# A change to a kernel

A Trainium2 kernel in Tile for eight cores. Each change is traced through the code before it is run; then its result is given, and at the end why.

## The inputs

From the reference program:

~~~python
kernel_name = 'mk_seq_postln_d1_jaxref_r4_5cb9ad'
_drawn_inputs = setup_float32
def setup_float32(seed: int=0):
    np.random.seed(seed)
    _w = jnp.asarray
    def _L0_attn_setup():
        import jax, jax.numpy as jnp
        import numpy as np
        B, S, E, H = (2, 512, 256, 16)
        D = E // H
        key = jax.random.key(0)
        ks = jax.random.split(key, 8)
        hidden_states = jax.random.normal(ks[0], (B, S, E), dtype=jnp.float32)
        Wq = jax.random.normal(ks[1], (E, E), dtype=jnp.float32) * 0.02
        Wk = jax.random.normal(ks[2], (E, E), dtype=jnp.float32) * 0.02
        Wv = jax.random.normal(ks[3], (E, E), dtype=jnp.float32) * 0.02
        bq = jnp.zeros((E,), jnp.float32)
        bk = jnp.zeros((E,), jnp.float32)
        bv = jnp.zeros((E,), jnp.float32)
        eye = jnp.eye(E, dtype=jnp.float32)
        Wfq = eye + jax.random.normal(ks[4], (E, E), dtype=jnp.float32) * 0.02
        Wfk = eye + jax.random.normal(ks[5], (E, E), dtype=jnp.float32) * 0.02
        bfq = jnp.zeros((E,), jnp.float32)
        bfk = jnp.zeros((E,), jnp.float32)
        return dict(hidden_states=hidden_states, Wq=Wq, bq=bq, Wk=Wk, bk=bk, Wv=Wv, bv=bv, Wfq=Wfq, bfq=bfq, Wfk=Wfk, bfk=bfk)
    _L0_attn_in = _L0_attn_setup()
    def _L0_ffn_setup():
        import jax, jax.numpy as jnp
        import numpy as np
        B, S, D, T = (4, 1024, 256, 8)
        key = jax.random.key(0)
        k1, k2, k3, k4 = jax.random.split(key, 4)
        x = jax.random.normal(k1, (B, S, D), dtype=jnp.float32)
        tile_sigs = jax.random.normal(k2, (T, D), dtype=jnp.float32)
        bound = 1.0 / np.sqrt(D)
        W = jax.random.uniform(k3, (T, D, D), minval=-bound, maxval=bound, dtype=jnp.float32)
        b = jax.random.uniform(k4, (T, D), minval=-bound, maxval=bound, dtype=jnp.float32)
        return {'x': x, 'tile_sigs': tile_sigs, 'W': W, 'b': b}
    _L0_ffn_in = _L0_ffn_setup()
    _d = {'L0_attn_hidden_states': _L0_attn_in['hidden_states'], 'L0_attn_Wq': _L0_attn_in['Wq'], 'L0_attn_bq': _L0_attn_in['bq'], 'L0_attn_Wk': _L0_attn_in['Wk'], 'L0_attn_bk': _L0_attn_in['bk'], 'L0_attn_Wv': _L0_attn_in['Wv'], 'L0_attn_bv': _L0_attn_in['bv'], 'L0_attn_Wfq': _L0_attn_in['Wfq'], 'L0_attn_bfq': _L0_attn_in['bfq'], 'L0_attn_Wfk': _L0_attn_in['Wfk'], 'L0_attn_bfk': _L0_attn_in['bfk'], 'L0_ffn_tile_sigs': _L0_ffn_in['tile_sigs'], 'L0_ffn_W': _L0_ffn_in['W'], 'L0_ffn_b': _L0_ffn_in['b']}
    _x0 = _d['L0_attn_hidden_states']
    _d['L0_attn_hidden_states'] = jax.random.normal(jax.random.fold_in(jax.random.key(0), 1), (4, 1024, 256), dtype=_x0.dtype)
    del _x0
    return _d
def setup_float32(seed=0):
    import zlib
    import numpy as np
    out = dict(_drawn_inputs(seed))
    spreads = {'L0_attn_bq': (0.0, 0.8),
     'L0_attn_bk': (0.0, 0.723),
     'L0_attn_bv': (0.0, 0.1),
     'L0_attn_bfq': (0.0, 0.414),
     'L0_attn_bfk': (0.0, 0.8)}
    factors = {'L0_attn_Wq': 3.13, 'L0_attn_Wfq': 3.15}
    for name, (base, spread) in spreads.items():
        noise = np.random.default_rng([zlib.crc32(name.encode()), seed]).standard_normal(out[name].shape)
        drawn = base * np.exp(spread * noise) if base else spread * noise
        out[name] = jnp.asarray(drawn.astype(out[name].dtype))
    for name, factor in factors.items():
        out[name] = (out[name] * factor).astype(out[name].dtype)
    return out
def setup_inputs():
    return {k: jnp.asarray(v).astype(jnp.bfloat16) for k, v in setup_float32(0).items()}
~~~

## The kernel

This version passes the check below.

~~~python
from contextlib import ExitStack
import concourse.bass as bass
from concourse import mybir
from concourse.libnrt import PhysicalAddress, logical_to_physical_core_id
from concourse.replica_groups import get_dma_mask_from_physical
ACT = mybir.ActivationFunctionType
ALU = mybir.AluOpType
AX = mybir.AxisListType
ET = mybir.EngineType
F32 = mybir.dt.float32
BF = mybir.dt.bfloat16
U32 = mybir.dt.uint32
EPS = 1e-5
PSUM = bass.MemoryType.PSUM
GROUPS = [list(range(8))]
def input_shard_spec():
    return {"L0_attn_hidden_states": (("core_a", "core_b"), "hbm", None)}
def kernel(tc, ins, outs):
    nc = tc.nc
    x_d = ins["L0_attn_hidden_states"]
    out_d = outs[0]
    pe, dve, act, pool = nc.tensor, nc.vector, nc.scalar, nc.gpsimd
    with (
        tc.tile_pool(name="const", bufs=1) as cp,
        tc.tile_pool(name="small", bufs=4) as sp,
        tc.tile_pool(name="xmp", bufs=4) as xp,
        tc.tile_pool(name="ps", bufs=4, space=PSUM) as ps,
        ExitStack() as es,
    ):
        def bank(tag, shape, dt=F32):
            return ps.tile(shape, dt, name=tag)
        wfk = cp.tile([128, 2, 256], BF, name="wfk")
        wk = cp.tile([128, 2, 256], BF, name="wk")
        x = cp.tile([128, 4, 256], BF, name="x")
        wv = cp.tile([128, 2, 256], BF, name="wv")
        wfq = cp.tile([128, 2, 256], BF, name="wfq")
        wq = cp.tile([128, 2, 256], BF, name="wq")
        wx = cp.tile([128, 8, 2, 256], BF, name="wx")
        bcol = cp.tile([128, 2, 2], BF, name="bcol")
        browk = cp.tile([1, 256], BF, name="browk")
        browq = cp.tile([128, 256], BF, name="browq")
        sig = cp.tile([128, 256], BF, name="sig")
        bx = cp.tile([128, 256], BF, name="bx")
        every = cp.tile([128, 8, 4, 256], BF, name="every")
        kvx = cp.tile([128, 2, 136], BF, name="kvx")
        ident = cp.tile([128, 128], BF, name="ident")
        ones = cp.tile([128, 256], BF, name="ones")
        biask = cp.tile([128, 256], BF, name="biask")
        biasq = cp.tile([128, 256], BF, name="biasq")
        biasv = cp.tile([128, 256], BF, name="biasv")
        sel = cp.tile([128, 256], BF, name="sel")
        dve.memset(ones[:], 1.0)
        dve.memset(sig[:], 0.0)
        dve.memset(browq[:], 0.0)
        dve.memset(biasv[:], 0.0)
        dve.memset(biask[:], 0.0)
        dve.memset(bx[:], 0.0)
        dve.memset(biasq[:], 0.0)
        dve.memset(sel[:], 0.0)
        dve.memset(sel[:, 64:65], 1.0)
        dve.memset(sel[:, 96:97], 1.0)
        rm = lambda n: ins[n][:, :].rearrange("(o p) m -> p o m", p=128)
        cm = lambda n: ins[n][:, :].rearrange("(p c) e -> p c e", c=2)
        xv = x_d[:, :, :].flatten().rearrange("(p j f) -> p j f", p=128, j=4)
        with tc.manual_schedule(engines={ET.Pool, ET.SP}):
            pool.memset(ident[:], 0.0)
            pool.affine_select(out=ident[:], in_=ident[:], compare_op=ALU.not_equal, fill=1.0, base=0, pattern=[[-1, 128]], channel_multiplier=1)
            pool.dma_start(out=browk[:], in_=ins["L0_attn_bfk"][:].unsqueeze(0))
            pool.dma_start(out=browq[0:1, :], in_=ins["L0_attn_bfq"][:].unsqueeze(0))
            pool.dma_start(out=bcol[:, :, 1], in_=ins["L0_attn_bq"][:].rearrange("(p c) -> p c", c=2))
            nc.scalar.preload_act_table_set("natural_log_exp_and_others")
            nc.sync.dma_start(out=wfk[:], in_=rm("L0_attn_Wfk"))
            nc.scalar.dma_start(out=x[:, 0:2], in_=xv[:, 0:2])
            nc.sync.dma_start(out=wk[:], in_=cm("L0_attn_Wk"))
            nc.scalar.dma_start(out=bcol[:, :, 0], in_=ins["L0_attn_bk"][:].rearrange("(p c) -> p c", c=2))
            nc.sync.dma_start(out=wv[:], in_=rm("L0_attn_Wv"))
            nc.scalar.dma_start(out=x[:, 2:4], in_=xv[:, 2:4])
            nc.sync.dma_start(out=wfq[:], in_=rm("L0_attn_Wfq"))
            nc.sync.dma_start(out=wq[:], in_=cm("L0_attn_Wq"))
            pool.dma_start(out=biasv[0:1, :], in_=ins["L0_attn_bv"][:].unsqueeze(0))
            pool.dma_start(out=sig[0:8, :], in_=ins["L0_ffn_tile_sigs"][:, :])
            pool.dma_start(out=bx[0:8, :], in_=ins["L0_ffn_b"][:, :])
            pool.dma_start(out=bx[32:40, :], in_=ins["L0_ffn_b"][:, :])
            for h in range(4):
                nc.sync.dma_start(
                    out=wx[:, 2 * h : 2 * h + 2], in_=ins["L0_ffn_W"][2 * h : 2 * h + 2, :, :].rearrange("t (c p) e -> p t c e", p=128)
                )
        cc = es.enter_context(tc.collective(replica_groups=GROUPS, shared_outs=[kvx[:], every[:]], sems=6))
        bm = cp.tile([128, 136], BF, name="bm")
        pool.memset(bm[:], 1.0)
        bmv = bm[:, 0:128].rearrange("p (h d) -> p h d", d=16)
        bm8 = bm[:, 128:136]
        pool.affine_select(out=bm8, in_=bm8, compare_op=ALU.is_ge, fill=0.0, base=0, pattern=[[-16, 8]], channel_multiplier=1)
        pool.affine_select(out=bm8, in_=bm8, compare_op=ALU.is_ge, fill=0.0, base=15, pattern=[[16, 8]], channel_multiplier=-1)
        pool.affine_select(out=bmv, in_=bmv, compare_op=ALU.is_ge, fill=0.0, base=0, pattern=[[-16, 8], [0, 16]], channel_multiplier=1)
        pool.affine_select(out=bmv, in_=bmv, compare_op=ALU.is_ge, fill=0.0, base=15, pattern=[[16, 8], [0, 16]], channel_multiplier=-1)
        iota8 = cp.tile([128, 8], F32, name="iota8")
        pool.iota(iota8[:], pattern=[[1, 8]], base=0, channel_multiplier=0, allow_small_or_imprecise_dtypes=True)
        ohp = cp.tile([128, 2, 128], BF, name="ohp")
        pool.memset(ohp[:], 0.0)
        inv256 = cp.tile([128, 1], BF, name="inv256")
        cen0 = cp.tile([128, 128], BF, name="cen0")
        cen1 = cp.tile([128, 128], BF, name="cen1")
        xT = cp.tile([128, 2, 512], BF, name="xT")
        wfkT = cp.tile([128, 2, 256], BF, name="wfkT")
        wfqT = cp.tile([128, 2, 256], BF, name="wfqT")
        rhsk = cp.tile([128, 2, 512], BF, name="rhsk")
        rhsq = cp.tile([128, 2, 256], BF, name="rhsq")
        ek = cp.tile([128, 4, 256], BF, name="ek")
        va = cp.tile([128, 4, 2, 136], BF, name="va")
        kvo = cp.tile([128, 2, 136], BF, name="kvo")
        eq = cp.tile([128, 4, 256], BF, name="eq")
        qT = cp.tile([128, 2, 512], BF, name="qT")
        sgn = cp.tile([128, 256], BF, name="sgn")
        sgnT = cp.tile([128, 2, 8], BF, name="sgnT")
        sgnc = cp.tile([128, 2, 9], BF, name="sgnc")
        attn = cp.tile([128, 4, 256], BF, name="attn")
        hT = cp.tile([128, 4, 2, 128], BF, name="hT")
        attnT = cp.tile([128, 2, 512], BF, name="attnT")
        bx1 = cp.tile([128, 256], BF, name="bx1")
        it = cp.tile([128, 8, 128], BF, name="it")
        bxs = cp.tile([128, 2, 256], BF, name="bxs")
        sq = cp.tile([128, 4, 2, 128], BF, name="sq")
        idxB = cp.tile([128, 512], BF, name="idxB")
        mk = cp.tile([128, 8, 512], BF, name="mk")
        oh = cp.tile([128, 2, 128], BF, name="oh")
        z = cp.tile([128, 4, 256], BF, name="z")
        cen = [cen0, cen1]
        def js(j):
            return slice(j * 128, (j + 1) * 128)
        def wT(tags, src, strided):
            split = len(tags) == 2
            p = [bank(t, [128, 256], BF) for t in tags] if split else bank(tags, [128, 2, 256], BF)
            for c in range(2):
                for o in range(2):
                    blk = src[:, o, bass.DynSlice(c, 128, 2)] if strided else src[:, o, js(c)]
                    pe.transpose(p[c][:, js(o)] if split else p[:, c, js(o)], blk, ident[:])
            return p
        def product(tags, w, wfT):
            split = len(tags) == 2
            p = [bank(t, [128, 256]) for t in tags] if split else bank(tags, [128, 2, 256])
            for i in range(2):
                for c in range(2):
                    pe.matmul(p[i][:] if split else p[:, i, :], w[:, c, js(i)], wfT[:, c, :], start=c == 0, stop=c == 1)
            return p
        def x_T(tag, h):
            p = bank(tag, [128, 2, 256], BF)
            for j in range(2):
                for c in range(2):
                    pe.transpose(p[:, c, js(j)], x[:, 2 * h + j, js(c)], ident[:])
            return p
        pk, nmk, zk, rz, pv_ = [None] * 4, [None] * 4, [None] * 4, [None] * 4, [None] * 4
        def k_mm(tag, j):
            pk[j] = bank(tag, [128, 256])
            for c in range(2):
                pe.matmul(pk[j][:], xT[:, c, js(j)], rhsk[:, c, 0:256], start=c == 0, stop=False)
            pe.matmul(pk[j][:], ones[:, 0:128], biask[:], start=False, stop=True)
        def v_mm(tag, *tiles):
            p = bank(tag, [128, len(tiles), 256])
            for i, j in enumerate(tiles):
                pv_[j] = p[:, i]
                for c in range(2):
                    pe.matmul(pv_[j], xT[:, c, js(j)], rhsk[:, c, 256:512], start=c == 0, stop=False)
                pe.matmul(pv_[j], ones[:, 0:128], biasv[:], start=False, stop=True)
        def k_max(j):
            nmk[j] = sp.tile([128, 1], F32, name="nmk")
            dve.tensor_reduce(nmk[j][:], pk[j][:], AX.X, ALU.max, negate=True)
        def k_exp(j):
            zk[j] = sp.tile([128, 1], F32, name="zk")
            act.activation(ek[:, j, :], pk[j][:], ACT.Exp, bias=nmk[j][:], accum_out=zk[j][:])
        def k_rz(j):
            rz[j] = sp.tile([128, 1], F32, name="rz")
            dve.reciprocal(rz[j][:], zk[j][:])
            pool.tensor_copy(va[:, j, :, 128:136], rz[j][:].unsqueeze(2).to_broadcast([128, 2, 8]))
        def v_scale(j):
            src = pv_[j].rearrange("p (g d) -> p g d", g=2)
            if j < 3:
                dve.tensor_scalar(va[:, j, :, 0:128], src, rz[j][:], None, ALU.mult)
            else:
                act.activation(va[:, j, :, 0:128], src, ACT.Copy, scale=rz[j][:])
        def kv_mm(kv, j):
            for g in range(2):
                pe.matmul(kv[:, g, :], ek[:, j, js(g)], va[:, j, g, :], start=j == 0 and g == 0, stop=j == 3 and g == 1)
        pq, nmq = [None] * 4, [None] * 4
        def q_mm(tag, j):
            pq[j] = bank(tag, [128, 256])
            for c in range(2):
                pe.matmul(pq[j][:], xT[:, c, js(j)], rhsq[:, c, :], start=c == 0, stop=False)
            pe.matmul(pq[j][:], ones[:, 0:128], biasq[:], start=False, stop=True)
        def q_max(j):
            nmq[j] = sp.tile([128, 1], F32, name="nmq")
            dve.tensor_reduce(nmq[j][:], pq[j][:], AX.X, ALU.max, negate=True)
        def q_exp(j):
            act.activation(eq[:, j, :], pq[j][:], ACT.Exp, bias=nmq[j][:])
        def q_T(j, eng):
            p = bank("b", [128, 2, 128], BF)
            for g in range(2):
                pe.transpose(p[:, g, :], eq[:, j, js(g)], ident[:])
            if eng == "v":
                dve.tensor_copy(qT[:, :, js(j)], p[:])
            else:
                act.copy(qT[:, :, js(j)], p[:])
        cx, hb = [None] * 4, [None] * 4
        def ctx(j, src):
            if src is kvo:
                cx[j] = bank("c", [128, 512])
            for g in range(2):
                pe.matmul(cx[j][:, 136 * g : 136 * g + 136], qT[:, g, js(j)], src[:, g, :], start=src is kvo and g == 0, stop=src is kvx and g == 1)
        def h_x(j):
            hb[j] = bank("b", [128, 2, 128])
            for c in range(2):
                pe.matmul(hb[j][:, c, :], x[:, j, js(c)], ident[:], start=c == 0, stop=False)
        def h_attn(j):
            for c in range(2):
                pe.matmul(hb[j][:, c, :], attn[:, j, js(c)], ident[:], start=False, stop=c == 1)
        def h_out(j):
            act.copy(hT[:, j], hb[j][:])
        def scores_x(j):
            for c in range(2):
                pe.matmul(cx[j][:, 272:281], xT[:, c, js(j)], sgnc[:, c, :], start=c == 0, stop=False)
        def scores_attn(j):
            for c in range(2):
                pe.matmul(cx[j][:, 272:281], attnT[:, c, js(j)], sgnc[:, c, :], start=False, stop=c == 1)
        def colsum(p, src, lo, hi):
            pe.matmul(p[:], ident[:], src[:], start=True, stop=False)
            for t in range(lo, hi):
                for c in range(2):
                    pe.matmul(p[:], sel[:, 56 - t : 184 - t], wx[:, t, c, :], start=False, stop=t == hi - 1 and c == 1)
        aT = [None] * 4
        def attn_T(j):
            aT[j] = bank("b", [128, 2, 128], BF)
            for c in range(2):
                pe.transpose(aT[j][:, c, :], attn[:, j, js(c)], ident[:])
        def attn_evac(j):
            act.copy(attnT[:, :, js(j)], aT[j][:])
        rds = [None] * 4
        def attn_den(j):
            rds[j] = sp.tile([128, 2, 8], F32, name="rd")
            dve.reciprocal(rds[j][:], cx[j][:, 0:272].rearrange("p (g n) -> p g n", g=2)[:, :, 128:136])
        def attn_out(j):
            dve.tensor_tensor(
                attn[:, j, :].rearrange("p (g h d) -> p g h d", g=2, d=16),
                cx[j][:, 0:272].rearrange("p (g n) -> p g n", g=2)[:, :, 0:128].rearrange("p g (h d) -> p g h d", d=16),
                rds[j][:].unsqueeze(3).to_broadcast([128, 2, 8, 16]),
                ALU.mult,
            )
        mxs, mis, dis, stds, e2s, oh8s, vbs, lvs, nvs, nmu = ([None] * 4 for _ in range(10))
        def r_max(j):
            mxs[j] = sp.tile([128, 8], F32, name="mx")
            dve.max(mxs[j][:], cx[j][:, 272:280])
        def r_idx(j):
            mis[j] = sp.tile([128, 8], U32, name="mi")
            dve.max_index(mis[j][:], mxs[j][:], cx[j][:, 272:280])
        def r_mean(j):
            if j % 2 == 0:
                nmu[j // 2] = sp.tile([128, 2], F32, name="nmu")
            dve.tensor_scalar(nmu[j // 2][:, j % 2 : j % 2 + 1], cx[j][:, 280:281], -1.0, None, ALU.mult)
        def r_diag(j):
            dis[j] = sp.tile([128, 1], BF, name="di")
            dve.tensor_copy(dis[j][:], mis[j][:, 0:1])
        def r_out(j):
            pi = bank("b", [128, 128])
            pe.matmul(pi[:], dis[j][:].to_broadcast([128, 128]), ident[:], start=True, stop=True)
            act.copy(idxB[:, js(j)], pi[:])
        def std(j):
            act.activation(sq[:, j], hT[:, j], ACT.Square)
        def std_mm(h):
            vbs[h] = bank("b", [128, 2])
            for jj in range(2):
                for c in range(2):
                    pe.matmul(vbs[h][:, jj : jj + 1], sq[:, 2 * h + jj, c], inv256[:], start=c == 0, stop=c == 1)
        def std_var(h):
            ms = sp.tile([128, 2], F32, name="ms")
            dve.tensor_tensor(ms[:], nmu[h][:], nmu[h][:], ALU.mult)
            nv = sp.tile([128, 2], F32, name="nv")
            dve.tensor_tensor(nv[:], ms[:], vbs[h][:], ALU.subtract)
            nvs[h] = sp.tile([128, 2], F32, name="nvs")
            dve.tensor_scalar(nvs[h][:], nv[:], 0.0, EPS, ALU.min, ALU.subtract)
        def std_ln(h):
            lvs[h] = sp.tile([128, 2], F32, name="lvB")
            act.activation(lvs[h][:], nvs[h][:], ACT.Ln, scale=-1.0)
        def std_out(h):
            stds[h] = sp.tile([128, 2], F32, name="std")
            act.activation(stds[h][:], lvs[h][:], ACT.Exp, scale=0.5)
        def idx_f(j):
            oh8s[j] = sp.tile([128, 1], F32, name="idxf")
            pool.tensor_copy(oh8s[j][:], mis[j][:, 0:1])
        def onehot(j):
            h, k = j // 2, j % 2
            for i, v in enumerate((stds[h], nmu[h])):
                pool.tensor_scalar(ohp[:, h, 32 * k + 8 * i : 32 * k + 8 * i + 8], iota8[:], oh8s[j][:], v[:, k : k + 1], ALU.is_equal, ALU.mult)
        def eps2(h):
            e2s[h] = sp.tile([128, 2], F32, name="e2")
            dve.tensor_scalar(e2s[h][:], nvs[h][:], -EPS, None, ALU.mult)
        def onehot_T(h):
            p = bank("b", [128, 128], BF)
            pe.transpose(p[:], ohp[:, h], ident[:])
            act.copy(oh[:, h], p[:])
        def mask(j, t0, t1):
            n = t1 - t0
            dve.tensor_tensor(mk[:, t0:t1, js(j)], idxB[:, js(j)].unsqueeze(1).to_broadcast([128, n, 128]), it[:, t0:t1, :], ALU.is_equal)
        def masked(j, t, n):
            xm = xp.tile([128, n, 2, 128], BF, name=f"xm{n}", bufs=2 if n == 2 else 4)
            dve.tensor_tensor(
                xm[:],
                hT[:, j].unsqueeze(1).to_broadcast([128, n, 2, 128]),
                mk[:, t : t + n, js(j)].unsqueeze(2).to_broadcast([128, n, 2, 128]),
                ALU.mult,
            )
            return j, t, n, xm
        pz = [None] * 4
        def ffn_begin(j):
            pz[j] = bank("c", [128, 256])
            for c in range(2):
                pe.matmul(pz[j][:, js(c)], hT[:, j, c], ident[:], start=c == 0, stop=False)
        def ffn_expert(j, t, n, xm, lo=0, hi=None):
            for k in range(lo, n if hi is None else hi):
                for c in range(2):
                    pe.matmul(pz[j][:], xm[:, k, c], wx[:, t + k, c, :], start=False, stop=False)
        def ffn_end(j):
            pe.matmul(pz[j][:], oh[:, j // 2], bxs[:, j % 2], start=False, stop=True)
        sts, mvs, nms, rss = [None] * 4, [None] * 4, [None] * 4, [None] * 4
        def ln2_st(j):
            sts[j] = sp.tile([128, 6], F32, name="st2")
            dve.bn_stats(sts[j][:], pz[j][:])
        def ln2_aggr(j):
            mvs[j] = sp.tile([128, 2], F32, name="mv2")
            dve.bn_aggr(mvs[j][:], sts[j][:])
        def ln2_neg(j):
            nms[j] = sp.tile([128, 1], F32, name="nm2")
            dve.tensor_scalar(nms[j][:], mvs[j][:, 0:1], -1.0, None, ALU.mult)
        def ln2_rstd(j):
            lv = sp.tile([128, 1], F32, name="lv")
            act.activation(lv[:], mvs[j][:, 1:2], ACT.Ln, bias=e2s[j // 2][:, j % 2 : j % 2 + 1])
            rss[j] = sp.tile([128, 1], F32, name="rs2")
            act.activation(rss[j][:], lv[:], ACT.Exp, scale=-0.5)
        def ln2_out(j):
            if j >= 2:
                dve.tensor_scalar(z[:, j], pz[j][:], mvs[j][:, 0:1], rss[j][:], ALU.subtract, ALU.mult)
            else:
                nmr = sp.tile([128, 1], F32, name="nmr")
                act.activation(nmr[:], nms[j][:], ACT.Copy, scale=rss[j][:])
                act.activation(z[:, j], pz[j][:], ACT.Identity, scale=rss[j][:], bias=nmr[:])
        def mask_pool(j, t0, t1):
            for t in range(t0, t1):
                pool.tensor_scalar(mk[:, t, js(j)], idxB[:, js(j)], float(t), None, ALU.is_equal)
        out_v = out_d[:, :, :].flatten().rearrange("(r p j f) -> p r j f", r=8, p=128, j=4)
        with tc.manual_schedule(engines={ET.PE, ET.DVE, ET.Activation, ET.Pool}):
            dve.memset(inv256[:], 1.0 / 256)
            dve.memset(cen1[:], -1.0 / 256)
            dve.memset(sgnc[:, :, 8:9], 1.0 / 256)
            dve.memset(bxs[:], 0.0)
            dve.tensor_tensor(cen0[:], ident[:], cen1[:], ALU.add)
            junk = bank("c", [128, 512])
            for _ in range(8):
                pe.matmul(junk[:, 0:256], ones[:, 0:128], ones[:], start=True, stop=True)
            p = wT("bb", wfk, True)
            dve.tensor_copy(wfkT[:, 0], p[0][:])
            act.copy(wfkT[:, 1], p[1][:])
            px = x_T("c", 0)
            dve.tensor_copy(xT[:, :, 0:256], px[:])
            p = product("bb", wk, wfkT)
            dve.tensor_copy(rhsk[:, 0, 0:256], p[0][:])
            act.copy(rhsk[:, 1, 0:256], p[1][:])
            pb = bank("c", [128, 256])
            for c in range(2):
                pe.matmul(pb[:], bcol[:, c, 0:1].to_broadcast([128, 128]), wfkT[:, c, :], start=c == 0, stop=c == 1)
            dve.tensor_tensor(biask[0:1, :], pb[0:1, :], browk[:], ALU.add)
            pvt = wT("c", wv, False)
            act.copy(rhsk[:, :, 256:512], pvt[:])
            px = x_T("b", 1)
            dve.tensor_copy(xT[:, :, 256:512], px[:])
            pwq = wT("c", wfq, True)
            act.copy(wfqT[:], pwq[:])
            k_mm("b", 0)
            k_mm("c", 1)
            k_mm("b", 2)
            k_mm("c", 3)
            for j in range(4):
                k_max(j)
                k_exp(j)
            v_mm("b", 0, 1)
            pqw = product("c", wq, wfqT)
            v_mm("b", 2)
            v_mm("c", 3)
            k_rz(0)
            k_rz(1)
            v_scale(0)
            k_rz(2)
            v_scale(1)
            k_rz(3)
            v_scale(2)
            act.copy(rhsq[:], pqw[:])
            v_scale(3)
            pqb = bank("c", [128, 256])
            pe.matmul(pqb[:], ones[:, 0:128], browq[:], start=True, stop=False)
            for c in range(2):
                pe.matmul(pqb[:], bcol[:, c, 1:2].to_broadcast([128, 128]), wfqT[:, c, :], start=False, stop=c == 1)
            act.copy(biasq[0:1, :], pqb[0:1, :])
            act.sign(sgn[:], sig[:])
            P1 = bank("b", [128, 256])
            colsum(P1, bx, 0, 4)
            pgs = bank("b", [128, 2, 8])
            pg = bank("b", [128, 2, 8])
            kv = bank("b", [128, 2, 136])
            for j in range(4):
                kv_mm(kv, j)
            for c in range(2):
                pe.matmul(pgs[:, c, :], sgn[:, js(c)], ident[:, 0:8], start=True, stop=True)
            for j in range(4):
                q_mm("c", j)
            dve.tensor_tensor(kvo[:], kv[:], bm[:].unsqueeze(1).to_broadcast([128, 2, 136]), ALU.mult)
            dve.tensor_copy(sgnT[:], pgs[:])
            act.copy(bx1[:], P1[:])
            s_kv = cc.sems[5]
            for arm in tc.SwitchCoreId([ET.Pool], n=128):
                me = arm.logical % 8
                peer = logical_to_physical_core_id(arm.logical - me + (me ^ 1), arm.node_id_4)
                pa = PhysicalAddress.from_phys(peer, node_id=arm.node_id_4)
                mask_ = get_dma_mask_from_physical(arm.pa.phys, peer)
                cc.remote_dma(kvx[:], kvo[:], remote_sem=s_kv, pid=pa.pnc, routing_id=pa.rid, dma_engine_mask=mask_)
            cc.wait_inc(s_kv, 16, acquire=[kvx[:]])
            pool.tensor_copy(it[:], iota8[:].unsqueeze(2).to_broadcast([128, 8, 128]))
            for c in range(2):
                for i in range(2):
                    pe.matmul(pg[:, c, :], cen[c ^ i][:], sgnT[:, i, :], start=i == 0, stop=i == 1)
            for j in range(3):
                q_max(j)
                q_exp(j)
            q_T(0, "v")
            dve.tensor_copy(sgnc[:, :, 0:8], pg[:])
            q_max(3)
            q_exp(3)
            q_T(1, "v")
            ctx(0, kvo)
            ctx(1, kvo)
            ctx(0, kvx)
            scores_x(0)
            ctx(1, kvx)
            scores_x(1)
            q_T(2, "a")
            q_T(3, "a")
            attn_den(0)
            attn_out(0)
            attn_den(1)
            attn_out(1)
            P2 = bank("b", [128, 256])
            colsum(P2, bx1, 4, 8)
            attn_T(0)
            h_x(0)
            attn_evac(0)
            for k in range(2):
                act.copy(bxs[32 * k : 32 * k + 32, k, :], P2[32 * k : 32 * k + 32, :])
            h_attn(0)
            ctx(2, kvo)
            ctx(2, kvx)
            scores_x(2)
            scores_attn(0)
            attn_T(1)
            h_x(1)
            h_attn(1)
            attn_evac(1)
            h_out(0)
            ctx(3, kvo)
            ctx(3, kvx)
            scores_x(3)
            scores_attn(1)
            r_max(0)
            attn_den(2)
            r_idx(0)
            r_diag(0)
            r_mean(0)
            attn_den(3)
            attn_out(2)
            r_max(1)
            r_idx(1)
            r_diag(1)
            r_mean(1)
            r_out(0)
            ffn_begin(0)
            attn_T(2)
            h_x(2)
            h_attn(2)
            h_out(1)
            attn_evac(2)
            r_out(1)
            mask_pool(0, 6, 8)
            mask(0, 0, 2)
            m = masked(0, 0, 2)
            ffn_expert(*m)
            mask(0, 2, 6)
            m = masked(0, 2, 2)
            attn_out(3)
            scores_attn(2)
            attn_T(3)
            h_x(3)
            h_attn(3)
            attn_evac(3)
            h_out(2)
            std(0)
            idx_f(0)
            idx_f(1)
            mask_pool(1, 4, 8)
            ffn_expert(*m)
            m = masked(0, 4, 4)
            scores_attn(3)
            r_max(2)
            std(1)
            h_out(3)
            ffn_expert(*m)
            r_idx(2)
            r_diag(2)
            r_mean(2)
            mask(1, 0, 4)
            m = masked(1, 0, 4)
            std_mm(0)
            std_var(0)
            std_ln(0)
            r_out(2)
            std_out(0)
            std(2)
            ffn_begin(1)
            ffn_expert(*m)
            r_max(3)
            r_idx(3)
            r_diag(3)
            r_mean(3)
            m = masked(1, 4, 4)
            eps2(0)
            onehot(0)
            onehot(1)
            mask_pool(2, 6, 8)
            r_out(3)
            onehot_T(0)
            std(3)
            mask(2, 0, 4)
            ffn_expert(*m)
            m = masked(2, 0, 4)
            ffn_end(0)
            std_mm(1)
            std_var(1)
            std_ln(1)
            std_out(1)
            ffn_begin(2)
            mask(2, 4, 6)
            for j in (2, 3):
                idx_f(j)
                onehot(j)
            ffn_expert(*m)
            m = masked(2, 4, 4)
            ffn_end(1)
            ffn_expert(*m, 0, 3)
            mask(3, 0, 4)
            ln2_st(0)
            mask(3, 4, 8)
            ln2_aggr(0)
            ln2_rstd(0)
            ln2_neg(0)
            onehot_T(1)
            ffn_expert(*m, 3, 4)
            ln2_out(0)
            m = masked(3, 0, 4)
            ffn_begin(3)
            ffn_expert(*m, 0, 1)
            ffn_end(2)
            ffn_expert(*m, 1, 4)
            ln2_st(1)
            eps2(1)
            ln2_aggr(1)
            ln2_rstd(1)
            m = masked(3, 4, 4)
            ln2_neg(1)
            ln2_out(1)
            ffn_expert(*m)
            ffn_end(3)
            ln2_st(2)
            ln2_aggr(2)
            ln2_rstd(2)
            ln2_out(2)
            ln2_st(3)
            ln2_aggr(3)
            ln2_rstd(3)
            ln2_out(3)
            pieces = [(0, 128, 0), (0, 128, 1), (0, 128, 2), (0, 64, 3), (64, 128, 3)]
            for arm in tc.SwitchCoreId([ET.Pool, ET.SP], n=128):
                me = arm.logical % 8
                base = arm.logical - me
                phys = [logical_to_physical_core_id(base + r, arm.node_id_4) for r in range(8)]
                if me:
                    pa = PhysicalAddress.from_phys(phys[0], node_id=arm.node_id_4)
                    mask_ = get_dma_mask_from_physical(phys[me], phys[0])
                    for i, (lo, hi, j) in enumerate(pieces):
                        cc.remote_dma(every[lo:hi, me, j], z[lo:hi, j], remote_sem=cc.sems[i], pid=pa.pnc, routing_id=pa.rid, dma_engine_mask=mask_)
                else:
                    inc = sum(bin(get_dma_mask_from_physical(phys[r], phys[0])).count("1") for r in range(1, 8))
                    for i, (lo, hi, j) in enumerate(pieces):
                        cc.wait_inc(cc.sems[i], inc, acquire=[every[lo:hi, 1:8, j]])
                        if lo == 0:
                            nc.sync.dma_start(out=out_v[:, 0, j], in_=z[:, j])
                        nc.sync.dma_start(out=out_v[lo:hi, 1:8, j], in_=every[lo:hi, 1:8, j])
~~~

## The check

Each version is built for the chip and then run in the instruction-level simulator with its race detector on. The run must end, and the outputs must be finite and agree with the reference within bounds. A version can fail by a data race, a semaphore race, a deadlock, NaN or inf, wrong values, a read of memory that it has not written, or a refusal by the build. The simulator fills memory that was never written with NaN and refuses most reads of bytes that still belong to an earlier tile. Tile gives a tile its slot at its first write; tiles of one tag take their slots in the order in which the code first writes them, while other ready work may be reordered; a deadlock over slots is found when the kernel is built.

## Change 1, to the kernel above

~~~diff
--- before.py
+++ after.py
@@ -48,7 +48,6 @@
         biask = cp.tile([128, 256], BF, name="biask")
         biasq = cp.tile([128, 256], BF, name="biasq")
         biasv = cp.tile([128, 256], BF, name="biasv")
-        sel = cp.tile([128, 256], BF, name="sel")
         dve.memset(ones[:], 1.0)
         dve.memset(sig[:], 0.0)
         dve.memset(browq[:], 0.0)
@@ -56,9 +55,6 @@
         dve.memset(biask[:], 0.0)
         dve.memset(bx[:], 0.0)
         dve.memset(biasq[:], 0.0)
-        dve.memset(sel[:], 0.0)
-        dve.memset(sel[:, 64:65], 1.0)
-        dve.memset(sel[:, 96:97], 1.0)
         rm = lambda n: ins[n][:, :].rearrange("(o p) m -> p o m", p=128)
         cm = lambda n: ins[n][:, :].rearrange("(p c) e -> p c e", c=2)
         xv = x_d[:, :, :].flatten().rearrange("(p j f) -> p j f", p=128, j=4)
@@ -117,7 +113,7 @@
         attn = cp.tile([128, 4, 256], BF, name="attn")
         hT = cp.tile([128, 4, 2, 128], BF, name="hT")
         attnT = cp.tile([128, 2, 512], BF, name="attnT")
-        bx1 = cp.tile([128, 256], BF, name="bx1")
+        sT = cp.tile([128, 2, 128], BF, name="sT")
         it = cp.tile([128, 8, 128], BF, name="it")
         bxs = cp.tile([128, 2, 256], BF, name="bxs")
         sq = cp.tile([128, 4, 2, 128], BF, name="sq")
@@ -221,11 +217,11 @@
         def scores_attn(j):
             for c in range(2):
                 pe.matmul(cx[j][:, 272:281], attnT[:, c, js(j)], sgnc[:, c, :], start=False, stop=c == 1)
-        def colsum(p, src, lo, hi):
-            pe.matmul(p[:], ident[:], src[:], start=True, stop=False)
-            for t in range(lo, hi):
-                for c in range(2):
-                    pe.matmul(p[:], sel[:, 56 - t : 184 - t], wx[:, t, c, :], start=False, stop=t == hi - 1 and c == 1)
+        def colsum(p):
+            for e in range(2):
+                for t in range(8):
+                    for c in range(2):
+                        pe.matmul(p[:, e, t : t + 1], wx[:, t, c, js(e)], ones[:, 0:1], start=c == 0, stop=c == 1)
         aT = [None] * 4
         def attn_T(j):
             aT[j] = bank("b", [128, 2, 128], BF)
@@ -350,6 +346,7 @@
             dve.memset(cen1[:], -1.0 / 256)
             dve.memset(sgnc[:, :, 8:9], 1.0 / 256)
             dve.memset(bxs[:], 0.0)
+            dve.memset(sT[:], 0.0)
             dve.tensor_tensor(cen0[:], ident[:], cen1[:], ALU.add)
             junk = bank("c", [128, 512])
             for _ in range(8):
@@ -398,8 +395,6 @@
                 pe.matmul(pqb[:], bcol[:, c, 1:2].to_broadcast([128, 128]), wfqT[:, c, :], start=False, stop=c == 1)
             act.copy(biasq[0:1, :], pqb[0:1, :])
             act.sign(sgn[:], sig[:])
-            P1 = bank("b", [128, 256])
-            colsum(P1, bx, 0, 4)
             pgs = bank("b", [128, 2, 8])
             pg = bank("b", [128, 2, 8])
             kv = bank("b", [128, 2, 136])
@@ -411,7 +406,6 @@
                 q_mm("c", j)
             dve.tensor_tensor(kvo[:], kv[:], bm[:].unsqueeze(1).to_broadcast([128, 2, 136]), ALU.mult)
             dve.tensor_copy(sgnT[:], pgs[:])
-            act.copy(bx1[:], P1[:])
             s_kv = cc.sems[5]
             for arm in tc.SwitchCoreId([ET.Pool], n=128):
                 me = arm.logical % 8
@@ -433,9 +427,9 @@
             q_exp(3)
             q_T(1, "v")
             ctx(0, kvo)
-            ctx(1, kvo)
             ctx(0, kvx)
             scores_x(0)
+            ctx(1, kvo)
             ctx(1, kvx)
             scores_x(1)
             q_T(2, "a")
@@ -444,14 +438,19 @@
             attn_out(0)
             attn_den(1)
             attn_out(1)
+            pcs = bank("b", [128, 2, 8])
+            colsum(pcs)
             P2 = bank("b", [128, 256])
-            colsum(P2, bx1, 4, 8)
             attn_T(0)
             h_x(0)
             attn_evac(0)
+            dve.tensor_copy(sT[:, :, 0:64].rearrange("p e (k n) -> p e k n", n=32)[:, :, :, 8:16], pcs[:].unsqueeze(2).to_broadcast([128, 2, 2, 8]))
             for k in range(2):
                 act.copy(bxs[32 * k : 32 * k + 32, k, :], P2[32 * k : 32 * k + 32, :])
             h_attn(0)
+            pe.matmul(P2[:], ident[:], bx[:], start=True, stop=False)
+            for e in range(2):
+                pe.matmul(P2[:, js(e)], sT[:, e], ident[:], start=False, stop=e == 1)
             ctx(2, kvo)
             ctx(2, kvx)
             scores_x(2)
~~~

### Trace

1. The diff, hunk by hunk.
 - `sel` (const tile, [128, 256] BF) and its three DVE memsets go.
 - `bx1` is replaced by `sT` [128, 2, 128] BF, with 512 bytes per partition either way.
 - `colsum(p)` becomes 32 matmuls with `wx` blocks stationary and `ones[:, 0:1]` moving, into `p[:, e, t : t + 1]`.
 - `dve.memset(sT[:], 0.0)` joins the start of the manual schedule.
 - `P1`, its colsum and `act.copy(bx1[:], P1[:])` go; tag `b` loses a tile.
 - `ctx(1, kvo)` moves behind `scores_x(0)`; tag `c`.
 - `pcs` (tag `b`, [128, 2, 8] F32) is added; `P2` loses its colsum at the declaration; a DVE copy from `pcs` to `sT` is added; three matmuls into `P2` are added after `h_attn(0)`.

2. Removed names. `sel` was read only by the old `colsum`; `bx1` was written by the removed ACT copy and read only by the removed `colsum(P2, bx1, 4, 8)`. Neither name survives. `bx` is still zeroed by DVE and filled at rows 0..7 and 32..39 by Pool DMAs, and is now read by `pe.matmul(P2[:], ident[:], bx[:], ...)`. No dangling operand is left.

3. New `colsum`: is the sum right? For e=0, t=0, c=0 the stationary operand is `wx[:, 0, 0, 0:128]`, K=128 partitions by M=128, and the moving operand is a column of ones. The output at partition m is the sum over p of W[0, p, m]; c=1 adds rows 128..255. A middle trip, e=0, t=7, fills column 7; the last, e=1, t=7, c=1, finishes `p[:, 1, 7]`. So `pcs[m, e, t]` is the column sum of W[t] at column 128e+m. `ones` is memset to 1.0 long before. The operands are BF in SBUF and the output is F32 in PSUM, which is legal.

4. Does the repeated `start` in one bank damage sums? The 16 groups share one bank. The Trainium skill's PSUM page states that a first matmul clears the written bits of the whole bank in the quadrants written, but not the data. Each group is c=0 then c=1 with no other group between, so c=1 still finds its own bit set. Earlier columns keep their data and receive no further matmul. The suspicion closes.

5. `sT` copy. The destination `sT[:, :, 0:64]` viewed as (k n), n=32, sliced 8:16, is [128, 2, 2, 8]. The source `pcs[:].unsqueeze(2)` is [128, 2, 1, 8] broadcast to the same shape. Columns 8..15 and 40..47 get the sums; the memset supplied zeros elsewhere. DVE may read PSUM and write BF to SBUF. `pcs` was filled by PE before this line in the code, so Tile records a read after write there.

6. Does the new product land where the old one did? The old `sel[:, 56 - t : 184 - t]` had its ones at output rows 8+t and 40+t. The new matmul yields P2[m, 128e+n] = sT[n, e, m], nonzero at m = 8+t and 40+t, with the sum for column 128e+n. The rows match, and `ident` with `bx` puts biases on 0..7 and 32..39. For flags, the bx matmul starts over all 256 columns, and the two halves accumulate with `start=False`. The arithmetic would be correct once these matmuls have run.

7. When is `P2` read compared with those matmuls? The code order after the change is:
 - `P2 = bank("b", [128, 256])`, a tile call only, with no write.
 - `attn_T(0)`, `h_x(0)`, `attn_evac(0)`.
 - `dve.tensor_copy(sT[...], pcs[...])`.
 - `act.copy(bxs[32 * k : 32 * k + 32, k, :], P2[32 * k : 32 * k + 32, :])` for k=0, then k=1.
 - `h_attn(0)`.
 - `pe.matmul(P2[:], ident[:], bx[:], start=True, stop=False)` and the two `sT` matmuls.

 Is there any write of `P2` before the ACT copies? The old `colsum(P2, bx1, 4, 8)` stood right after the declaration; its replacement `colsum(pcs)` writes a different tile. For k=0 the copy reads partitions 0..31 by 256 columns, and for k=1 partitions 32..63, all without a prior writer.

8. Can scheduling put the writes first? Dependences are traced in code order: the copies come first, so the later matmul is a write after a read of `P2`, and must wait for the copies. The block is `tc.manual_schedule` over PE, DVE, Activation and Pool, so the printed order is also each of these engines' order. Nothing can make the copies see the matmul results.

9. What do the copies meet? A slot is given at the first write, so at the copies `P2` owns no written bank. Tag `b` banks have been used by `q_T`, `kv` and others, so whichever bank stood there would hold another tile's bytes or unwritten ones. How the builder handles a tile read before its slot exists is not shown, but the printed lines establish a read of bytes that this tile never received. Were old bytes let through, `bxs` rows 0..63 would be wrong and `ffn_end` would use them; that comes later.

10. Could it be a wait cycle instead? PE writes `P2` after the ACT reads; ACT reaches them after `attn_evac(0)`, which needs `attn_T(0)`, issued earlier on PE. No edge returns from the copies to a later PE instruction, because no earlier writer is recorded. No cycle follows from the printed lines.

11. Tag `b`: the first writes now run pcs, aT[0], hb[0], P2, then aT[1]. `pcs` is released by the DVE copy, aT[0] by `attn_evac(0)`, P2 by its accessors, and hb[0] by `h_out(0)`. aT[1] can take the bank of `pcs`. Removing `P1` only loosens the earlier order kv, pgs, pg, qT.

12. The `ctx` move: for j=1 the kvo pair still precedes the kvx pair and `scores_x(1)`, in its own `c` bank. `ctx(0, kvx)` now waits for the exchange ahead of `ctx(1, kvo)`. The Pool transfer reads `kvo`, already computed, and needs none of the `ctx` matmuls, so this delays without a cycle.

13. Weighing: steps 3 to 6 show a sound recomputation, but the two ACT copies of step 7 precede every write of `P2`, on every schedule. The first failure expected is the read of a never-written tile. A refusal by the build is the smaller alternative, since a tile without a slot is read; wrong values come only if the read were tolerated.

Verdict before the run: it reads memory that it has not written, or goes out of bounds (chance of passing: 2 in 100).

### Result

The version read memory that it had not written, or went out of bounds.

~~~text
concourse.bass_interp.WorkerFailure: Worker process crashed during simulation: 1 (exit code 1), 2 (exit code 1), 5 (exit code 1), 6 (exit code 1)
Worker 1 raised RuntimeError: Attempt to read data for psum tensor b_583 (id: 34) accessed memory that's potentially conflicting with
- b_304 (line 31, id: 17)
- b_540 (line 31, id: 32)
~~~

## Trying a fix

Steps 7 and 9 found it. Counting the `bank` calls with `junk` as 1, id 34 (b_583) is `P2`, id 32 (b_540) the tile of `q_T(3)`, id 17 (b_304) that of `v_mm("b", 2)`. The `bxs` copies must follow the three matmuls into `P2`.

~~~diff
--- before.py
+++ after.py
@@ -446,10 +446,10 @@
             attn_evac(0)
             dve.tensor_copy(sT[:, :, 0:64].rearrange("p e (k n) -> p e k n", n=32)[:, :, :, 8:16], pcs[:].unsqueeze(2).to_broadcast([128, 2, 2, 8]))
-            for k in range(2):
-                act.copy(bxs[32 * k : 32 * k + 32, k, :], P2[32 * k : 32 * k + 32, :])
             h_attn(0)
             pe.matmul(P2[:], ident[:], bx[:], start=True, stop=False)
             for e in range(2):
                 pe.matmul(P2[:, js(e)], sT[:, e], ident[:], start=False, stop=e == 1)
+            for k in range(2):
+                act.copy(bxs[32 * k : 32 * k + 32, k, :], P2[32 * k : 32 * k + 32, :])
             ctx(2, kvo)
             ctx(2, kvx)
~~~

The copies now read all 256 columns after PE wrote them. ACT waits there for PE, which needs `sT` from DVE and `attn` of `attn_out(0)`; neither needs a later ACT instruction. Tag `b` holds `pcs`, aT[0], hb[0] and `P2` in its 4 slots, and the first two are released before aT[1] and hb[1]. The rounding of the sums to BF in `sT` is a small risk. Chance of passing: 91 in 100.

The patched version passed the check.

The pass confirms that the two copies belong behind the `sT` matmuls, and that tag `b` still fits its 4 slots; the patched version was not run on a chip. The patch cures the fault and keeps every part of the change. It gives up no overlap that the values allow: the copies need those matmuls, and `attn_evac(1)`, next on ACT, needs `attn_T(1)`, which is later on PE anyway. No other printed reader stands ahead of its tile's first write.

## Why change 1 failed

`P2 = bank("b", [128, 256])` only declares the tile. Tile takes its dependences from code order, so a read in front of every write waits for none of them, and the later matmul waits for the read instead. Before the change, `colsum(P2, bx1, 4, 8)` filled the tile at its declaration, ahead of the copies.

A chip would be harmed (not run): the copies would take whatever the bank holds into `bxs` rows 0 to 63, and `ffn_end` multiplies those rows by `oh`.

The trace in hindsight. The verdict before the run was right. Step 7 decided it by listing the ACT copies ahead of every write of `P2`; step 8 closed the escape through reordering, and step 9 named other tiles' bytes, as the message does. Step 9 left the builder's treatment of a tile read before its first write open: the result settles that the version builds and the simulator refuses the read. Step 10's finding of no wait cycle fits a run that reached the simulator. Steps 3 to 6, 11 and 12 agree with the pass of the patched version, which keeps the column sums, the `sT` layout, the tag order and the moved `ctx(1, kvo)`. The trace named no second fault, and none showed.

To carry over. When a helper that both filled a tile and stood beside its declaration is replaced, find the writes that now fill the tile and check that every reader left in place still comes, in code order, after the last write whose result it needs.
